# Causal mask of later query tiles moved to the Vector engine; first attention tiles and early second-matmul turns rescheduled

A Trainium2 kernel in raw Bass for eight cores, reviewed for correctness before it was run.

## The reference

~~~python
import numpy as np
import jax
import jax.numpy as jnp
def _softmax(x, axis=-1):
    return jax.nn.softmax(x, axis=axis)
def _gelu(x):
    return jax.nn.gelu(x, approximate=True)
def _silu(x):
    return jax.nn.silu(x)
def _sigmoid(x):
    return jax.nn.sigmoid(x)
def _layernorm(x, axis=-1, eps=1e-5):
    m = jnp.mean(x, axis=axis, keepdims=True)
    v = jnp.var(x, axis=axis, keepdims=True)
    return (x - m) / jnp.sqrt(v + eps)
def _scatter_add(tgt, idx, src, axis=0):
    return tgt.at[idx].add(src)
def _segment_sum(src, seg, n):
    return jax.ops.segment_sum(src, seg, n)
kernel_name = 'mk_prb_d1_jaxref_1024_3d6b6d'
def setup_inputs(seed: int = 0):
    np.random.seed(seed)
    _w = jnp.asarray
    def _L0_attn_setup():
        import jax, jax.numpy as jnp
        import numpy as np
        D_K = 128
        key = jax.random.key(seed)
        ks = jax.random.split(key, 5)
        B, T, D = (4, 2048, 1024)
        scale = 0.02
        return {'x': jax.random.normal(ks[0], (B, T, D), dtype=jnp.float32), 'Wq': jax.random.normal(ks[1], (D, D_K), dtype=jnp.float32) * scale, 'Wk': jax.random.normal(ks[2], (D, D_K), dtype=jnp.float32) * scale, 'Wv': jax.random.normal(ks[3], (D, D_K), dtype=jnp.float32) * scale, 'Wo': jax.random.normal(ks[4], (D_K, D), dtype=jnp.float32) * scale}
    _L0_attn_in = _L0_attn_setup()
    def _L0_ffn_setup():
        import jax, jax.numpy as jnp
        import numpy as np
        B, S, D_MODEL, D_FF = (4, 2048, 1024, 4096)
        def _quantum_transform(hidden, theta, w_real, w_imag):
            imag = w_imag * jnp.sin(theta + hidden * 0.1)
            quantum_phase = jnp.cos(theta) * w_real + jnp.sin(theta) * w_imag
            return hidden + quantum_phase * imag * 0.1
        key = jax.random.key(seed)
        ks = jax.random.split(key, 8)
        return {'x': jax.random.normal(ks[0], (B, S, D_MODEL), dtype=jnp.float32), 'W1': jax.random.normal(ks[1], (D_MODEL, D_FF), dtype=jnp.float32) * (1.0 / np.sqrt(D_MODEL)), 'b1': jnp.zeros((D_FF,), dtype=jnp.float32), 'quantum_phases': jax.random.normal(ks[2], (D_FF,), dtype=jnp.float32) * (2.0 * np.pi), 'quantum_weights_real': jax.random.normal(ks[3], (D_FF,), dtype=jnp.float32) * 0.1, 'quantum_weights_imag': jax.random.normal(ks[4], (D_FF,), dtype=jnp.float32) * 0.1, 'W2': jax.random.normal(ks[5], (D_FF, D_MODEL), dtype=jnp.float32) * (1.0 / np.sqrt(D_FF)), 'b2': jnp.zeros((D_MODEL,), dtype=jnp.float32)}
    _L0_ffn_in = _L0_ffn_setup()
    _d = {
        "L0_attn_x": _L0_attn_in["x"],
        "L0_attn_Wq": _L0_attn_in["Wq"],
        "L0_attn_Wk": _L0_attn_in["Wk"],
        "L0_attn_Wv": _L0_attn_in["Wv"],
        "L0_attn_Wo": _L0_attn_in["Wo"],
        "L0_ffn_W1": _L0_ffn_in["W1"],
        "L0_ffn_b1": _L0_ffn_in["b1"],
        "L0_ffn_quantum_phases": _L0_ffn_in["quantum_phases"],
        "L0_ffn_quantum_weights_real": _L0_ffn_in["quantum_weights_real"],
        "L0_ffn_quantum_weights_imag": _L0_ffn_in["quantum_weights_imag"],
        "L0_ffn_W2": _L0_ffn_in["W2"],
        "L0_ffn_b2": _L0_ffn_in["b2"],
    }
    _x0 = _d["L0_attn_x"]
    _d["L0_attn_x"] = jax.random.normal(jax.random.fold_in(jax.random.key(seed), 1), (16, 2048, 1024), dtype=_x0.dtype)
    del _x0
    return _d
def reference(L0_attn_x, L0_attn_Wq, L0_attn_Wk, L0_attn_Wv, L0_attn_Wo, L0_ffn_W1, L0_ffn_b1, L0_ffn_quantum_phases, L0_ffn_quantum_weights_real, L0_ffn_quantum_weights_imag, L0_ffn_W2, L0_ffn_b2):
    def _L0_attn_ref(x, Wq, Wk, Wv, Wo):
        import jax, jax.numpy as jnp
        import numpy as np
        D_K = 128
        Q = x @ Wq
        K = x @ Wk
        V = x @ Wv
        d_k = Q.shape[-1]
        logits = jnp.einsum('bqd,bkd->bqk', Q, K) * d_k ** (-0.5)
        T = logits.shape[-1]
        causal = jnp.triu(jnp.ones((T, T), dtype=bool), k=1)
        logits = jnp.where(causal, -jnp.inf, logits)
        attn = jax.nn.softmax(logits, axis=-1)
        out = jnp.einsum('bqk,bkd->bqd', attn, V)
        return out @ Wo
    def _L0_ffn_ref(x, W1, b1, quantum_phases, quantum_weights_real, quantum_weights_imag, W2, b2):
        import jax, jax.numpy as jnp
        import numpy as np
        B, S, D_MODEL, D_FF = (4, 2048, 1024, 4096)
        def _quantum_transform(hidden, theta, w_real, w_imag):
            imag = w_imag * jnp.sin(theta + hidden * 0.1)
            quantum_phase = jnp.cos(theta) * w_real + jnp.sin(theta) * w_imag
            return hidden + quantum_phase * imag * 0.1
        hidden = jnp.einsum('bsd,df->bsf', x, W1) + b1
        q = _quantum_transform(hidden, quantum_phases, quantum_weights_real, quantum_weights_imag)
        act = jax.nn.relu(q)
        return jnp.einsum('bsf,fd->bsd', act, W2) + b2
    x = L0_attn_x
    xn = _layernorm(x, axis=-1)
    x = x + _L0_attn_ref(xn, L0_attn_Wq, L0_attn_Wk, L0_attn_Wv, L0_attn_Wo) + _L0_ffn_ref(xn, L0_ffn_W1, L0_ffn_b1, L0_ffn_quantum_phases, L0_ffn_quantum_weights_real, L0_ffn_quantum_weights_imag, L0_ffn_W2, L0_ffn_b2)
    return x
~~~

## The kernel before

This version passed the check below.

~~~python
import math
import numpy as np
import ml_dtypes
from contextlib import ExitStack
import concourse.bass as bass
import concourse.mybir as mybir
from concourse.bass_utils import run_bass_kernel_spmd
F32 = mybir.dt.float32
BF16 = mybir.dt.bfloat16
AF = mybir.ActivationFunctionType
ALU = mybir.AluOpType
AX = mybir.AxisListType
NCORE = 8
T = 2048
D = 1024
DK = 128
DFF = 4096
NSEQ = 2
NTOK = NSEQ * T
NCD = D // 128
NCF = DFF // 128
GT = 256
NG = NTOK // GT
GPS = T // GT
QSCALE = float(DK) ** -0.5
LNEPS = 1e-5
LAG = 5
NRB = 12
XBAR = 4
WARM = 140
RELU_ACT = 16
HEAD = 2
NWIDE = 6
PIECES = (1,) * 20 + (2,) * 6
NPIECE = len(PIECES)
FIRST = [sum(PIECES[:p]) for p in range(NPIECE)]
PIECE_OF = [p for p in range(NPIECE) for _ in range(PIECES[p])]
MAGIC = 1.5 * 2.0 ** 23
PI_HI = 3.140625
PI_LO = math.pi - PI_HI
class Queue:
    def __init__(self, sem):
        self.sem = sem
        self.count = 0
        self.items = []
        self.passed = {}
    def after(self, *tokens):
        for tok in tokens:
            if tok is None:
                continue
            sem, value = tok
            if self.passed.get(sem.name, 0) >= value:
                continue
            self.passed[sem.name] = value
            self.items.append(lambda e, sem=sem, value=value: e.wait_ge(sem, value))
    def do(self, fn):
        self.items.append(fn)
    def mark(self, fn):
        self.count += 1
        self.items.append(lambda e: fn(e).then_inc(self.sem, 1))
        return (self.sem, self.count)
    def run(self, engine):
        for fn in self.items:
            fn(engine)
class Landing:
    def __init__(self, sem):
        self.sem = sem
        self.n = 0
    def start(self, queue, fn):
        self.n += 16
        queue.do(lambda e: fn(e).then_inc(self.sem, 16))
        return (self.sem, self.n)
def build_nc():
    nc = bass.Bass("TRN2", target_bir_lowering=False)
    def dram(name, shape, dt=F32, kind="ExternalInput"):
        return nc.dram_tensor(name, shape, dt, kind=kind).ap()
    x_in = dram("x", [NTOK, D])
    w1 = dram("w1", [D * DFF])
    w2 = dram("w2", [DFF * D])
    wqkv = dram("wqkv", [128, 3 * NCD * DK])
    wo = dram("wo", [DK, D])
    fpar = dram("fpar", [128, 4 * NCF + 8])
    b2rep = dram("b2rep", [128, D])
    maskd = dram("maskd", [128, 128], BF16)
    idn = dram("idn", [128, 128], BF16)
    out = dram("out", [NTOK, D], kind="ExternalOutput")
    with ExitStack() as ctx:
        def sbuf(name, shape, dt=F32):
            return ctx.enter_context(nc.sbuf_tensor(name, shape, dt))
        def psum(name, shape, dt=F32):
            return ctx.enter_context(nc.psum_tensor(name, shape, dt))
        def sem(name):
            return ctx.enter_context(nc.semaphore(name))
        W1_sb = sbuf("W1_sb", [128, NCD * DFF], BF16)
        W2_sb = sbuf("W2_sb", [128, NCF * D], BF16)
        Wqkv_sb = sbuf("Wqkv_sb", [128, 3 * NCD * DK], BF16)
        Wq_sb, Wk_sb, Wv_sb = (Wqkv_sb[:, i * NCD * DK:(i + 1) * NCD * DK]
                               for i in range(3))
        Wo_sb = sbuf("Wo_sb", [128, D], BF16)
        fp_sb = sbuf("fp_sb", [128, 4 * NCF + 8])
        fc_sb = fp_sb[:, 4 * NCF:4 * NCF + 8]
        Rp_sb = sbuf("Rp_sb", [128, NCF])
        ph_sb = sbuf("ph_sb", [128, NCF])
        idn_sb = sbuf("idn_sb", [128, 128], BF16)
        mask_sb = sbuf("mask_sb", [128, 128], BF16)
        X = [sbuf(f"X{i}", [128, D]) for i in range(5)]
        xn_tm = sbuf("xn_tm", [128, D], BF16)
        xn = [sbuf(f"xn{i}", [128, NCD * GT], BF16) for i in range(3)]
        Q_fm = sbuf("Q_fm", [128, GT], BF16)
        K_fm = sbuf("K_fm", [128, T], BF16)
        V_tm = sbuf("V_tm", [128, T], BF16)
        lg = sbuf("lg", [128, T])
        pr = sbuf("pr", [128, T], BF16)
        pT = sbuf("pT", [128, T], BF16)
        diag = sbuf("diag", [128, 128], BF16)
        o_fm = [sbuf(f"o_fm{i}", [128, GT], BF16) for i in range(2)]
        rb = [sbuf(f"rb{i}", [128, GT], BF16) for i in range(NRB)]
        ss = [sbuf(f"ss{i}", [128, GT], BF16) for i in range(2)]
        u2 = [sbuf(f"u2{i}", [128, GT]) for i in range(2)]
        bn = [sbuf(f"bn{i}", [128, 12]) for i in range(2)]
        mv = [sbuf(f"mv{i}", [128, 2]) for i in range(2)]
        rs = [sbuf(f"rs{i}", [128, 2]) for i in range(2)]
        mx = sbuf("mx", [128, 8])
        sm = [sbuf(f"sm{i}", [128, 2]) for i in range(2)]
        psO = [psum(f"psO{i}", [128, 512]) for i in range(4)]
        psW = [psum(f"psW{i}", [128, 512]) for i in range(2)]
        psA = [psum(f"psA{i}", [128, 512]) for i in range(2)]
        pe = Queue(sem("s_pe"))
        dve = Queue(sem("s_dve"))
        act = Queue(sem("s_act"))
        pool = Queue(sem("s_pool"))
        sp = Queue(sem("s_sp"))
        land = lambda name: Landing(sem(name))
        l_const = land("l_const")
        l_idn = land("l_idn")
        l_mask = land("l_mask")
        l_b2 = [land(f"l_b2_{i}") for i in range(5)]
        l_w1 = [land(f"l_w1_{i}") for i in range(NPIECE)]
        l_w2 = [land(f"l_w2_{i}") for i in range(NPIECE)]
        l_wqkv = land("l_wqkv")
        l_xt = land("l_xt")
        l_pt = land("l_pt")
        l_wo = land("l_wo")
        l_x = [land(f"l_x{i}") for i in range(5)]
        l_h = [land(f"l_h{i}") for i in range(4)]
        l_o = [[land(f"l_o{i}{h}") for h in range(2)] for i in range(5)]
        t_x = {}
        def load_x(tile, buf, *free):
            sp.after(*free)
            t_x[tile] = l_x[buf].start(sp, lambda e: e.dma_start(
                X[buf][:], x_in[tile * 128:(tile + 1) * 128, :]))
        t_const = l_const.start(sp, lambda e: e.dma_start(fp_sb[:], fpar))
        t_idn = l_idn.start(act, lambda e: e.dma_start(idn_sb[:], idn))
        t_half = {}
        for tile in range(4):
            t_half[tile] = l_h[tile].start(sp, lambda e, tile=tile: e.dma_start(
                X[tile][:, 0:512], x_in[tile * 128:(tile + 1) * 128, 0:512]))
            t_x[tile] = l_x[tile].start(act, lambda e, tile=tile: e.dma_start(
                X[tile][:, 512:D], x_in[tile * 128:(tile + 1) * 128, 512:D]))
        t_mask = l_mask.start(sp, lambda e: e.dma_start(mask_sb[:], maskd))
        t_w1, t_w2 = {}, {}
        def load_w1(p):
            cols = NCD * PIECES[p] * 128
            src = w1[FIRST[p] * 128 * D:FIRST[p] * 128 * D + 128 * cols].rearrange(
                "(p c) -> p c", p=128)
            dst = W1_sb[:, FIRST[p] * D:FIRST[p] * D + cols]
            t_w1[p] = l_w1[p].start(pool, lambda e: e.dma_start(dst, src))
        def load_w2(p):
            cols = PIECES[p] * D
            src = w2[FIRST[p] * 128 * D:FIRST[p] * 128 * D + 128 * cols].rearrange(
                "(p c) -> p c", p=128)
            dst = W2_sb[:, FIRST[p] * D:FIRST[p] * D + cols]
            t_w2[p] = l_w2[p].start(pool, lambda e: e.dma_start(dst, src))
        def w1_block(c, k):
            p = PIECE_OF[c]
            at = FIRST[p] * D + (k * PIECES[p] + c - FIRST[p]) * 128
            return W1_sb[:, at:at + 128]
        t_ones = dve.mark(lambda e: e.memset(diag[:], 1.0))
        pe.after(t_ones)
        def idle_work(n):
            for _ in range(n):
                pe.do(lambda e: e.matmul(psO[3][:, 0:128], diag[:], diag[:], start=True,
                                         stop=True, skip_group_check=True))
        idle_work(WARM)
        b1c = fp_sb[:, 0:NCF]
        thc = fp_sb[:, NCF:2 * NCF]
        wrc = fp_sb[:, 2 * NCF:3 * NCF]
        wic = fp_sb[:, 3 * NCF:4 * NCF]
        tmp = [lg[:, i * NCF:(i + 1) * NCF] for i in range(6)]
        act.do(lambda e: e.preload_act_table_set("trig_and_small"))
        def angles():
            dve.after(t_const)
            k0 = dve.mark(lambda e: e.tensor_scalar(
                tmp[0], thc, 1.0 / math.pi, MAGIC, ALU.mult, ALU.add))
            dve.after(k0)
            k1 = dve.mark(lambda e: e.tensor_scalar(
                tmp[0], tmp[0], MAGIC, None, ALU.subtract))
            dve.after(k1)
            k2 = dve.mark(lambda e: e.scalar_tensor_tensor(
                tmp[1], tmp[0], -PI_HI, thc, ALU.mult, ALU.add))
            dve.after(k2)
            k3 = dve.mark(lambda e: e.scalar_tensor_tensor(
                tmp[1], tmp[0], -PI_LO, tmp[1], ALU.mult, ALU.add))
            act.after(k3)
            act.do(lambda e: e.activation(tmp[2], tmp[1], AF.Sin))
            t_sc = act.mark(lambda e: e.activation(
                tmp[3], tmp[1], AF.Sin, bias=fc_sb[:, 0:1]))
            return t_sc
        def phases(t_sc):
            dve.after(t_sc)
            k4 = dve.mark(lambda e: e.tensor_tensor(tmp[4], tmp[3], wrc, ALU.mult))
            k5 = dve.mark(lambda e: e.tensor_tensor(tmp[5], tmp[2], wic, ALU.mult))
            dve.after(k5)
            k6 = dve.mark(lambda e: e.tensor_tensor(tmp[4], tmp[4], tmp[5], ALU.add))
            dve.after(k6)
            t_rp = dve.mark(lambda e: e.scalar_tensor_tensor(
                Rp_sb[:], tmp[4], 0.1, wic, ALU.mult, ALU.mult))
            t_ph = dve.mark(lambda e: e.scalar_tensor_tensor(
                ph_sb[:], b1c, 0.1, tmp[1], ALU.mult, ALU.add))
            return t_rp, t_ph
        bank_no = [0]
        bank_free = [None, None]
        def take_bank():
            b = bank_no[0] % 2
            bank_no[0] += 1
            return b, bank_free[b]
        t_xn = {}
        xn_buf = [g % 3 for g in range(NG)]
        t_tm_free = {}
        f1_done = {}
        ln_ix = [0]
        def ln_stats(tile, buf):
            i = ln_ix[0] % 2
            ln_ix[0] += 1
            dve.after(t_half.get(tile, t_x[tile]))
            dve.do(lambda e: e.bn_stats(bn[i][:, 0:6], X[buf][:, 0:512]))
            dve.after(t_x[tile])
            t = dve.mark(lambda e: e.bn_stats(bn[i][:, 6:12], X[buf][:, 512:1024]))
            dve.after(t)
            t = dve.mark(lambda e: e.bn_aggr(mv[i][:], bn[i][:]))
            pool.after(t)
            t = pool.mark(lambda e: e.tensor_scalar(
                rs[i][:, 0:1], mv[i][:, 1:2], LNEPS, None, ALU.add))
            pool.after(t, t_const)
            t = pool.mark(lambda e: e.tensor_tensor(
                rs[i][:, 1:2], rs[i][:, 0:1], fc_sb[:, 1:2], ALU.pow))
            return i, t
        def ln_norm(buf, st, tm, tm_key):
            i, t = st
            dve.after(t, t_tm_free.get(tm_key))
            return dve.mark(lambda e: e.tensor_scalar(
                tm, X[buf][:], mv[i][:, 0:1], rs[i][:, 1:2],
                ALU.subtract, ALU.mult))
        def ln_transpose(tile, tm, tm_key, t_norm, copier):
            g, tt = divmod(tile, 2)
            b, free = take_bank()
            ps = psA[b][:].bitcast(BF16)
            pe.after(t_norm, t_idn, free)
            for k in range(NCD):
                fn = lambda e, k=k: e.transpose(
                    ps[:, k * 128:(k + 1) * 128], tm[:, k * 128:(k + 1) * 128],
                    idn_sb[:])
                if k < NCD - 1:
                    pe.do(fn)
            t = pe.mark(fn)
            t_tm_free[tm_key] = t
            copier.after(t, f1_done[g - 3] if g >= 3 else None)
            dst = xn[xn_buf[g]][:].rearrange("p (k n) -> p k n", k=NCD)[
                :, :, tt * 128:(tt + 1) * 128]
            src = ps.rearrange("p (k n) -> p k n", k=NCD)
            t_xn[g, tt] = bank_free[b] = copier.mark(
                (lambda e: e.copy(dst, src)) if copier is act else
                (lambda e: e.tensor_copy(dst, src)))
        def ln_move(tile, t_norm):
            g, tt = divmod(tile, 2)
            dst = xn[xn_buf[g]][:].rearrange("p (k n) -> p k n", k=NCD)[
                :, :, tt * 128:(tt + 1) * 128]
            sp.after(t_norm, f1_done[g - 3] if g >= 3 else None)
            t_xn[g, tt] = t_tm_free["tm"] = l_xt.start(
                sp, lambda e: e.dma_start_transpose(dst, xn_tm[:]))
        t_q, t_k, t_v = {}, {}, {}
        def qk(g):
            b, free = take_bank()
            xg = xn[xn_buf[g]]
            pe.after(t_xn[g, 0], t_xn[g, 1], t_wqkv, free)
            for col, w in ((0, Wq_sb), (GT, Wk_sb)):
                for k in range(NCD):
                    fn = lambda e, k=k, col=col, w=w: e.matmul(
                        psA[b][:, col:col + GT], w[:, k * DK:(k + 1) * DK],
                        xg[:, k * GT:(k + 1) * GT], start=(k == 0),
                        stop=(k == NCD - 1), skip_group_check=True)
                    if col == 0 or k < NCD - 1:
                        pe.do(fn)
            t = pe.mark(fn)
            pos = (g % GPS) * GT
            act.after(t)
            t_q[g] = act.mark(lambda e: e.activation(
                Q_fm[:], psA[b][:, 0:GT], AF.Copy, scale=QSCALE))
            t_k[g] = bank_free[b] = act.mark(lambda e: e.copy(
                K_fm[:, pos:pos + GT], psA[b][:, GT:2 * GT]))
        def vv(g):
            b, free = take_bank()
            xg = xn[xn_buf[g]]
            pe.after(t_wqkv, free)
            for tt in range(2):
                for k in range(NCD):
                    fn = lambda e, k=k, tt=tt: e.matmul(
                        psA[b][:, tt * 128:(tt + 1) * 128],
                        xg[:, k * GT + tt * 128:k * GT + (tt + 1) * 128],
                        Wv_sb[:, k * DK:(k + 1) * DK], start=(k == 0),
                        stop=(k == NCD - 1), skip_group_check=True)
                    if tt == 0 or k < NCD - 1:
                        pe.do(fn)
            t = pe.mark(fn)
            pos = (g % GPS) * GT
            act.after(t)
            t_v[g] = bank_free[b] = act.mark(lambda e: e.copy(
                V_tm[:, pos:pos + GT], psA[b][:, 0:GT]))
        state = {"exp": None, "pt": None, "pv": None}
        t_max, t_exp, t_diag, t_pt, t_o = {}, {}, {}, {}, {}
        wo_done = {}
        seg_w = lambda J, si: min((J % 16 + 1) * 128 - si * 512, 512)
        n_seg = lambda J: (J % 16) // 4 + 1
        def logits(J, si):
            g, half = divmod(J, 2)
            w = seg_w(J, si)
            last = si == n_seg(J) - 1
            b, free = take_bank()
            pe.after(t_q[g], t_k[g], t_mask, t_idn, free)
            fn = lambda e: e.matmul(
                psA[b][:, 0:w], Q_fm[:, half * 128:(half + 1) * 128],
                K_fm[:, si * 512:si * 512 + w], start=True, stop=not last,
                skip_group_check=True)
            if last:
                pe.do(fn)
                fn = lambda e: e.matmul(
                    psA[b][:, w - 128:w], idn_sb[:], mask_sb[:], start=False,
                    stop=True, skip_group_check=True)
            t = pe.mark(fn)
            dve.after(t, state["exp"])
            t = dve.mark(lambda e: e.tensor_scalar(
                lg[:, si * 512:si * 512 + w], psA[b][:, 0:w], 1.0, None,
                ALU.mult, ALU.max, accum_out=mx[:, si:si + 1]))
            bank_free[b] = t
            if last:
                dve.after(t)
                t_max[J] = dve.mark(lambda e: e.tensor_reduce(
                    mx[:, 4:5], mx[:, 0:si + 1], AX.X, ALU.max, negate=True))
        def expo(J):
            n = (J % 16 + 1) * 128
            act.do(lambda e: e.preload_act_table_set("exp_and_others"))
            act.after(t_max[J], state["pt"])
            state["exp"] = t_exp[J] = act.mark(lambda e: e.activation(
                pr[:, 0:n], lg[:, 0:n], AF.Exp, bias=mx[:, 4:5],
                accum_out=sm[J % 2][:, 0:1]))
            act.do(lambda e: e.preload_act_table_set("trig_and_small"))
            dve.after(t_exp[J])
            t = dve.mark(lambda e: e.reciprocal(sm[J % 2][:, 1:2], sm[J % 2][:, 0:1]))
            if J >= 2 * (XBAR - 1):
                dve.after(t)
                state["exp"] = t_diag[J] = dve.mark(lambda e: e.tensor_scalar(
                    pr[:, 0:n], pr[:, 0:n], sm[J % 2][:, 1:2], None, ALU.mult))
                return
            dve.after(t, state["pt"])
            t_diag[J] = dve.mark(lambda e: e.tensor_scalar(
                diag[:], idn_sb[:], sm[J % 2][:, 1:2], None, ALU.mult))
        def probs_move(J):
            n = (J % 16 + 1) * 128
            dst = pT[:, 0:n].rearrange("p (c q) -> p c q", q=128)
            sp.after(t_diag[J], state["pv"])
            state["pt"] = t_pt[J, n_seg(J) - 1] = l_pt.start(
                sp, lambda e: e.dma_start_transpose(dst, pr[:, 0:n]))
        def probs_t(J, si):
            w = seg_w(J, si)
            b, free = take_bank()
            pe.after(t_diag[J], free)
            for c in range(w // 128):
                fn = lambda e, c=c: e.matmul(
                    psA[b][:, c * 128:(c + 1) * 128],
                    pr[:, si * 512 + c * 128:si * 512 + (c + 1) * 128],
                    diag[:], start=True, stop=True, skip_group_check=True)
                if c < w // 128 - 1:
                    pe.do(fn)
            state["pt"] = t = pe.mark(fn)
            act.after(t)
            t_pt[J, si] = bank_free[b] = act.mark(lambda e: e.copy(
                pT[:, si * 512:si * 512 + w], psA[b][:, 0:w]))
        def weighted(J):
            g, half = divmod(J, 2)
            qi = J % 16
            b, free = take_bank()
            pe.after(t_pt[J, n_seg(J) - 1], t_v[g], free)
            for c in range(qi + 1):
                fn = lambda e, c=c: e.matmul(
                    psA[b][:, 0:128], V_tm[:, c * 128:(c + 1) * 128],
                    pT[:, c * 128:(c + 1) * 128], start=(c == 0),
                    stop=(c == qi), skip_group_check=True)
                if c < qi:
                    pe.do(fn)
            state["pv"] = t = pe.mark(fn)
            act.after(t, wo_done[g - 2] if g >= 2 else None)
            t_o[J] = bank_free[b] = act.mark(lambda e: e.copy(
                o_fm[g % 2][:, half * 128:(half + 1) * 128], psA[b][:, 0:128]))
        passes = [(g, a, b) for a, b in ((0, 6), (6, 12), (12, 18), (18, 25), (25, 32))
                  for g in range(2)]
        passes += [(g, 0, NCF) for g in range(2, NG)]
        units = [(0, c) for c in range(HEAD)]
        for c in range(NCF):
            units.append((1, c))
            if c + HEAD < NCF:
                units.append((0, c + HEAD))
        units += [(g, c) for g in range(2, NG) for c in range(NCF)]
        NU = len(units)
        unit_of = {units[u]: u for u in range(NU)}
        turns = [(unit_of[g, c], c == a, c == b - 1, b == NCF)
                 for g, a, b in passes for c in range(a, b)]
        wide = psW + psO
        wide_ss = [ss[0][:], ss[1][:]] + [
            lg[:, 1536 + 128 * i:1664 + 128 * i].bitcast(BF16) for i in range(NWIDE - 2)]
        rb_free = [(i, None) for i in range(NRB)]
        rb_of, rb_ix = {}, {}
        t_sin, t_stt, t_relu = {}, {}, {}
        bank_out = [None] * 4
        res = {}
        t_res = {}
        def f1(u):
            g, c = units[u]
            xg = xn[xn_buf[g]]
            bank = wide[u] if u < NWIDE else psW[u % 2]
            sines = wide_ss[u] if u < NWIDE else ss[u % 2][:]
            old = u - NWIDE if u < NWIDE + 2 else u - 2
            pe.after(t_w1[PIECE_OF[c]], t_xn[g, 0], t_xn[g, 1], t_stt.get(old))
            for k in range(NCD):
                fn = lambda e, k=k: e.matmul(
                    bank[:, 0:GT], w1_block(c, k), xg[:, k * GT:(k + 1) * GT],
                    start=(k == 0), stop=(k == NCD - 1), skip_group_check=True)
                if k < NCD - 1:
                    pe.do(fn)
            t = pe.mark(fn)
            f1_done[g] = t
            act.after(t, t_ph, t_stt.get(old))
            t_sin[u] = act.mark(lambda e: e.activation(
                sines, bank[:, 0:GT], AF.Sin, scale=0.1, bias=ph_sb[:, c:c + 1]))
            if u >= 1:
                relu(u - 1)
            dve.after(t_sin[u], t_rp, t_relu[u - 2] if 2 <= u < RELU_ACT + 2 else None)
            t_stt[u] = dve.mark(lambda e: e.scalar_tensor_tensor(
                u2[u % 2][:], sines, Rp_sb[:, c:c + 1],
                bank[:, 0:GT], ALU.mult, ALU.add))
        def on_act(u):
            return 4 <= u < RELU_ACT and u % 2 == 0
        def relu(u):
            c = units[u][1]
            i, free = rb_free.pop(0)
            rb_of[u] = rb[i]
            if on_act(u):
                act.after(t_stt[u], free)
                t_relu[u] = act.mark(lambda e: e.activation(
                    rb_of[u][:], u2[u % 2][:], AF.Relu, bias=b1c[:, c:c + 1]))
            else:
                dve.after(t_stt[u], free)
                t_relu[u] = dve.mark(lambda e: e.tensor_scalar(
                    rb_of[u][:], u2[u % 2][:], b1c[:, c:c + 1], 0.0,
                    ALU.add, ALU.max))
            rb_ix[u] = i
        def evict(g, i, done, final):
            tt, h = divmod(i, 2)
            xt = X[res[g][tt]]
            dve.after(done, t_res[g][tt] if final else None)
            partial[g, i] = bank_out[i] = dve.mark(lambda e: e.tensor_tensor(
                xt[:, h * 512:(h + 1) * 512], psO[i][:],
                xt[:, h * 512:(h + 1) * 512], ALU.add))
            return bank_out[i]
        def store(g, i, t):
            tt, h = divmod(i, 2)
            buf = res[g][tt]
            tile = 2 * g + tt
            sp.after(t)
            return l_o[buf][h].start(sp, lambda e: e.dma_start(
                out[tile * 128:(tile + 1) * 128, h * 512:(h + 1) * 512],
                X[buf][:, h * 512:(h + 1) * 512]))
        x_free = []
        partial = {}
        def wo_share(g):
            pe.after(t_wo, t_o[2 * g], t_o[2 * g + 1])
            for i in range(4):
                tt, h = divmod(i, 2)
                fn = lambda e, i=i, tt=tt, h=h: e.matmul(
                    psO[i][:], o_fm[g % 2][:, tt * 128:(tt + 1) * 128],
                    Wo_sb[:, h * 512:(h + 1) * 512], start=False,
                    stop=False, skip_group_check=True)
                if i < 3:
                    pe.do(fn)
            wo_done[g] = pe.mark(fn)
        def f2(ns):
            us = [turns[n][0] for n in ns]
            g = units[us[0]][0]
            first, last, final = turns[ns[0]][1], turns[ns[-1]][2], turns[ns[-1]][3]
            for u in us:
                pe.after(t_relu[u], t_w2[PIECE_OF[units[u][1]]])
            for i in range(4):
                tt, h = divmod(i, 2)
                if first:
                    pe.after(bank_out[i] if ns[0] else t_stt.get(2 + i))
                for u in us:
                    c = units[u][1]
                    fn = lambda e, i=i, tt=tt, h=h, u=u, c=c: e.matmul(
                        psO[i][:], rb_of[u][:, tt * 128:(tt + 1) * 128],
                        W2_sb[:, c * D + h * 512:c * D + (h + 1) * 512],
                        start=first and u == us[0], stop=last and u == us[-1],
                        skip_group_check=True)
                    if u == us[-1] and (last or i == 3):
                        done = pe.mark(fn)
                    else:
                        pe.do(fn)
                if last:
                    t = evict(g, i, done, final)
                    if final:
                        t = store(g, i, t)
                        if h == 1:
                            buf = res[g][tt]
                            x_free.append((buf, (
                                (l_o[buf][0].sem, l_o[buf][0].n), t)))
            for u in us:
                rb_free.append((rb_ix[u], done))
            for fn in after_turn.pop(ns[-1], []):
                fn()
        plan = {}
        after_turn = {}
        def at(slot, fn):
            plan.setdefault(slot, []).append(fn)
        ln_state = {}
        def take_x(tile):
            buf, free = x_free.pop(0)
            load_x(tile, buf, *free)
            return buf
        def plan_ln(g):
            base = 32 * (g - 2)
            a, b = 2 * g, 2 * g + 1
            def load(tile):
                ln_state[tile] = 4 if tile == 4 else take_x(tile)
            def stats(tile):
                ln_state[tile] = (ln_state[tile], ln_stats(tile, ln_state[tile]))
            def norm(tile):
                buf, st = ln_state[tile]
                t = ln_norm(buf, st, xn_tm[:], "tm")
                ln_state[tile] = t
                x_free.append((buf, (t,)))
            def trans(tile):
                if tile >= 2 * XBAR:
                    ln_move(tile, ln_state[tile])
                else:
                    ln_transpose(tile, xn_tm[:], "tm", ln_state[tile], dve)
            if a == 4:
                ln_state[a] = 4
            else:
                at(base + 6, lambda: load(a))
            sa, na, lb, ta, sb, nb, tb = {
                2: (21, 22, 23, 25, 30, 31, 33), 3: (12, 13, 15, 30, 20, 31, 33),
            }.get(g, (10, 15, 15, 18, 22, 26, 27))
            at(base + sa, lambda: stats(a))
            at(base + na, lambda: norm(a))
            at(base + lb, lambda: load(b))
            at(base + ta, lambda: trans(a))
            at(base + sb, lambda: stats(b))
            at(base + nb, lambda: norm(b))
            at(base + tb, lambda: trans(b))
        def usual_lag(slot):
            return 9 if slot < 62 else LAG
        lag = {}
        def plan_tile(J, l0, e0, t0, p0):
            for si in range(n_seg(J)):
                at(l0 + si, lambda si=si: logits(J, si))
                at(t0 + 2 * (si // 2), lambda si=si: probs_t(J, si))
            at(e0, lambda: expo(J))
            at(p0, lambda: weighted(J))
            for slot, less in ((2, 2), (3, 2), (4, 1), (5, 1)):
                lag[e0 + slot] = usual_lag(e0 + slot) - less
        def plan_att(g):
            base = 32 * (g - 1)
            a, b = 2 * g, 2 * g + 1
            at(base + 3, lambda: qk(g))
            at(base + 4, lambda: vv(g))
            for si in range(n_seg(a)):
                at(base + 5 + si, lambda si=si: logits(a, si))
                at(base + (16, 18, 20, 21)[si], lambda si=si: logits(b, si))
            at(base + 10, lambda: expo(a))
            at(base + 22, lambda: expo(b))
            at(base + 11, lambda: probs_move(a))
            at(base + 26, lambda: weighted(a))
            at(base + 28, lambda: probs_move(b))
            at(base + 33, lambda: weighted(b))
            few = 2 if a % 16 >= 4 else 3
            for s, e, left in ((12, 14, few), (14, 17, 3), (17, 19, 4),
                               (24, 26, few), (26, 29, 3), (29, 33, 4)):
                for slot in range(base + s, base + e):
                    lag[slot] = left
        def plan_res(g):
            base = 32 * g
            def load(tt):
                res.setdefault(g, []).append(take_x(2 * g + tt))
            for tt in range(2):
                at(base + 16 + 2 * tt, lambda tt=tt: load(tt))
                at(base + 19 + 2 * tt, lambda tt=tt: add_b2(g, tt, t_x[2 * g + tt]))
            at(base + 14, lambda: wo_share(g))
        def add_b2(g, tt, *ready):
            buf = res[g][tt]
            pool.after(*ready)
            t = l_b2[buf].start(pool, lambda e: e.dma_start(
                X[buf][:], b2rep, accum_op=ALU.add))
            t_res.setdefault(g, []).append(t)
        tms = [(xn_tm[:], "tm"), (pr[:, 0:D], "p0"), (pr[:, D:2 * D], "p1"),
               (lg[:, 1024:1536].bitcast(BF16), "lg")]
        sts, norms = {}, {}
        def norm(tile):
            norms[tile] = ln_norm(tile, sts[tile], *tms[tile])
        def stats(tile):
            sts[tile] = ln_stats(tile, tile)
        t_sc = angles()
        pool.after(t_sc)
        for p in range(4):
            load_w1(p)
        stats(0)
        load_w1(4)
        t_rp, t_ph = phases(t_sc)
        stats(1)
        load_w1(5)
        load_w1(6)
        norm(0)
        norm(1)
        ln_transpose(0, *tms[0], norms[0], act)
        idle_work(8)
        ln_transpose(1, *tms[1], norms[1], act)
        idle_work(10)
        stats(2)
        stats(3)
        norm(2)
        norm(3)
        def load_all(*pieces):
            for which, p in pieces:
                (load_w1 if which == 1 else load_w2)(p)
        load_all((2, 0), (2, 1), (2, 2), (2, 3), (2, 4), (2, 5), (1, 7), (1, 8), (1, 9),
                 (1, 10))
        t_wqkv = l_wqkv.start(pool, lambda e: e.dma_start(Wqkv_sb[:], wqkv))
        load_all((1, 11), (2, 6), (2, 7), (1, 12), (2, 8), (2, 9), (2, 10), (2, 11),
                 (1, 13), (1, 14))
        t_wo = l_wo.start(pool, lambda e: e.dma_start(Wo_sb[:], wo))
        load_all((1, 15), (1, 16), (1, 17), (2, 12), (2, 13), (1, 18), (2, 14), (2, 15),
                 (2, 16), (2, 17), (1, 19), (1, 20), (1, 21), (2, 18), (2, 19), (1, 22),
                 (2, 20), (2, 21), (2, 22), (1, 23), (1, 24), (1, 25), (2, 23), (2, 24),
                 (2, 25))
        at(0, lambda: idle_work(8))
        for tile in (2, 3):
            at(1, lambda tile=tile: ln_transpose(tile, *tms[tile], norms[tile], act))
            at(1, lambda: idle_work(16))
        at(16, lambda: load_x(4, 4, t_stt[14]))
        def first_attention():
            state["exp"] = t_rp
            dve.after(t_tm_free["lg"], t_ph)
            state["pt"] = t_tm_free["p1"]
            act.after(t_tm_free["p0"])
        res[0], res[1] = [0, 1], [2, 3]
        turn_of = {p: sum(b - a for _, a, b in passes[:p]) for p in range(11)}
        for g, p in ((0, 6), (1, 7)):
            after_turn[turn_of[p] + 2] = [lambda g=g: wo_share(g)]
            after_turn[turn_of[p + 1] - 1] = [lambda g=g: [
                add_b2(g, tt, partial[g, 2 * tt], partial[g, 2 * tt + 1])
                for tt in range(2)]]
        for g, slot in ((0, 20), (1, 28), (2, 37)):
            at(slot, lambda g=g: qk(g))
            at(slot + 1, lambda g=g: vv(g))
        at(22, first_attention)
        plan_tile(0, 22, 23, 27, 29)
        plan_tile(1, 24, 27, 31, 32)
        plan_tile(2, 33, 34, 38, 39)
        plan_tile(3, 35, 38, 42, 43)
        plan_tile(4, 40, 43, 47, 50)
        plan_tile(5, 48, 54, 58, 62)
        for slot in range(64):
            lag.setdefault(slot, usual_lag(slot))
        for g in range(2, NG):
            plan_ln(g)
        for g in range(2, NG):
            if g >= XBAR - 1:
                plan_att(g)
            plan_res(g)
        pass_end = [n for n in range(NU) if turns[n][2]]
        end_of = [min(e for e in pass_end if e >= n) for n in range(NU)]
        nxt = 0
        for slot in range(NU + 4):
            if slot < NU:
                f1(slot)
            elif slot == NU:
                relu(NU - 1)
            for fn in plan.pop(slot, []):
                fn()
            while nxt < NU and slot - nxt >= lag.get(slot, LAG):
                end = end_of[nxt]
                ns = [nxt] if nxt < end - 2 else list(range(nxt, end + 1))
                if len(ns) > 1 and slot < end + min(3, lag.get(slot, LAG)):
                    break
                assert all(turns[n][0] < slot for n in ns)
                f2(ns)
                nxt = ns[-1] + 1
        assert nxt == NU and not plan and not after_turn
        for buf in range(5):
            for h in range(2):
                if l_o[buf][h].n:
                    sp.after((l_o[buf][h].sem, l_o[buf][h].n))
        with nc.Block() as block:
            @block.sync
            def _(e):
                sp.run(e)
            @block.gpsimd
            def _(e):
                pool.run(e)
            @block.vector
            def _(e):
                dve.run(e)
            @block.scalar
            def _(e):
                act.run(e)
            @block.tensor
            def _(e):
                pe.run(e)
    return nc
def kernel(L0_attn_x, L0_attn_Wq, L0_attn_Wk, L0_attn_Wv, L0_attn_Wo,
           L0_ffn_W1, L0_ffn_b1, L0_ffn_quantum_phases,
           L0_ffn_quantum_weights_real, L0_ffn_quantum_weights_imag,
           L0_ffn_W2, L0_ffn_b2):
    f32 = lambda a: np.ascontiguousarray(np.asarray(a, dtype=np.float32))
    x = f32(L0_attn_x)
    wq, wk, wv, wo = f32(L0_attn_Wq), f32(L0_attn_Wk), f32(L0_attn_Wv), f32(L0_attn_Wo)
    w1, w2 = f32(L0_ffn_W1), f32(L0_ffn_W2)
    b2 = f32(L0_ffn_b2)
    def by_piece(w, axes):
        return np.concatenate([np.ascontiguousarray(
            w(slice(128 * FIRST[p], 128 * (FIRST[p] + PIECES[p]))).transpose(axes)
        ).reshape(-1) for p in range(NPIECE)])
    w1r = by_piece(lambda f: w1[:, f].reshape(NCD, 128, -1), (1, 0, 2))
    w2r = by_piece(lambda f: w2[f].reshape(-1, 128, D), (1, 0, 2))
    rows = lambda w: w.reshape(NCD, 128, DK).transpose(1, 0, 2).reshape(128, NCD * DK)
    wqkv = np.ascontiguousarray(np.concatenate([rows(wq), rows(wk), rows(wv)], axis=1))
    per_feat = lambda a: f32(a).reshape(NCF, 128).T
    fpar = np.ascontiguousarray(np.concatenate(
        [per_feat(L0_ffn_b1), per_feat(L0_ffn_quantum_phases),
         per_feat(L0_ffn_quantum_weights_real),
         per_feat(L0_ffn_quantum_weights_imag)], axis=1))
    b2rep = np.ascontiguousarray(np.broadcast_to(b2.reshape(1, D), (128, D)))
    maskd = np.where(np.triu(np.ones((128, 128), dtype=bool), k=1),
                     np.float32(-1e9), np.float32(0.0)).astype(ml_dtypes.bfloat16)
    idn = np.eye(128, dtype=ml_dtypes.bfloat16)
    fcst = np.zeros((128, 8), dtype=np.float32)
    fcst[:, 0] = math.pi / 2
    fcst[:, 1] = -0.5
    fpar = np.ascontiguousarray(np.concatenate([fpar, fcst], axis=1))
    nc = build_nc()
    in_maps = []
    for i in range(NCORE):
        xc = np.ascontiguousarray(x[NSEQ * i:NSEQ * (i + 1)].reshape(NTOK, D))
        in_maps.append({
            "x": xc, "w1": w1r, "w2": w2r, "wqkv": wqkv, "wo": wo,
            "fpar": fpar, "b2rep": b2rep, "maskd": maskd, "idn": idn,
        })
    res = run_bass_kernel_spmd(nc, in_maps, core_ids=list(range(NCORE)))
    outs = [r["out"].reshape(NSEQ, T, D) for r in res.results]
    return np.ascontiguousarray(np.concatenate(outs, axis=0))
~~~

## The change

For query tiles from `VMASK = 6` on, the causal mask is no longer accumulated in PSUM by an identity matmul. VectorE adds it to the diagonal 128 columns and takes a separate maximum there, which saves TensorE work. The softmax scaling of the first six tiles becomes its own step, `scale(J)`, one slot after the exponential, so that VectorE does not wait at once on ScalarE. The first six attention tiles are spread evenly over slots 22 to 63, and the lag rules for the early FFN turns are simplified to match.

~~~diff
--- before.py
+++ after.py
@@ -27,8 +27,9 @@
 LAG = 5
 NRB = 12
 XBAR = 4
 WARM = 140
+VMASK = 6
 RELU_ACT = 16
 HEAD = 2
 NWIDE = 6
 PIECES = (1,) * 20 + (2,) * 6
@@ -325,36 +326,53 @@
             g, half = divmod(J, 2)
             w = seg_w(J, si)
             last = si == n_seg(J) - 1
             b, free = take_bank()
+            on_pe = last and J < VMASK
             pe.after(t_q[g], t_k[g], t_mask, t_idn, free)
             fn = lambda e: e.matmul(
                 psA[b][:, 0:w], Q_fm[:, half * 128:(half + 1) * 128],
-                K_fm[:, si * 512:si * 512 + w], start=True, stop=not last,
+                K_fm[:, si * 512:si * 512 + w], start=True, stop=not on_pe,
                 skip_group_check=True)
-            if last:
+            if on_pe:
                 pe.do(fn)
                 fn = lambda e: e.matmul(
                     psA[b][:, w - 128:w], idn_sb[:], mask_sb[:], start=False,
                     stop=True, skip_group_check=True)
             t = pe.mark(fn)
             dve.after(t, state["exp"])
-            t = dve.mark(lambda e: e.tensor_scalar(
-                lg[:, si * 512:si * 512 + w], psA[b][:, 0:w], 1.0, None,
-                ALU.mult, ALU.max, accum_out=mx[:, si:si + 1]))
+            seen = w - 128 if last and not on_pe else w
+            if seen:
+                t = dve.mark(lambda e: e.tensor_scalar(
+                    lg[:, si * 512:si * 512 + seen], psA[b][:, 0:seen], 1.0, None,
+                    ALU.mult, ALU.max, accum_out=mx[:, si:si + 1]))
+            top = si if seen else si - 1
+            if last and not on_pe:
+                top += 1
+                own = lg[:, si * 512 + seen:si * 512 + w]
+                dve.after(t_mask)
+                t = dve.mark(lambda e: e.tensor_tensor(
+                    own, psA[b][:, seen:w], mask_sb[:], ALU.add))
+                dve.after(t)
+                t = dve.mark(lambda e: e.tensor_reduce(
+                    mx[:, top:top + 1], own, AX.X, ALU.max))
             bank_free[b] = t
             if last:
                 dve.after(t)
                 t_max[J] = dve.mark(lambda e: e.tensor_reduce(
-                    mx[:, 4:5], mx[:, 0:si + 1], AX.X, ALU.max, negate=True))
+                    mx[:, 5:6], mx[:, 0:top + 1], AX.X, ALU.max, negate=True))
         def expo(J):
             n = (J % 16 + 1) * 128
             act.do(lambda e: e.preload_act_table_set("exp_and_others"))
             act.after(t_max[J], state["pt"])
             state["exp"] = t_exp[J] = act.mark(lambda e: e.activation(
-                pr[:, 0:n], lg[:, 0:n], AF.Exp, bias=mx[:, 4:5],
+                pr[:, 0:n], lg[:, 0:n], AF.Exp, bias=mx[:, 5:6],
                 accum_out=sm[J % 2][:, 0:1]))
             act.do(lambda e: e.preload_act_table_set("trig_and_small"))
+            if J >= 2 * XBAR - 2:
+                scale(J)
+        def scale(J):
+            n = (J % 16 + 1) * 128
             dve.after(t_exp[J])
             t = dve.mark(lambda e: e.reciprocal(sm[J % 2][:, 1:2], sm[J % 2][:, 0:1]))
             if J >= 2 * (XBAR - 1):
                 dve.after(t)
@@ -555,9 +573,9 @@
                 ln_state[a] = 4
             else:
                 at(base + 6, lambda: load(a))
             sa, na, lb, ta, sb, nb, tb = {
-                2: (21, 22, 23, 25, 30, 31, 33), 3: (12, 13, 15, 30, 20, 31, 33),
+                2: (21, 22, 23, 27, 29, 33, 34), 3: (12, 13, 15, 30, 20, 31, 33),
             }.get(g, (10, 15, 15, 18, 22, 26, 27))
             at(base + sa, lambda: stats(a))
             at(base + na, lambda: norm(a))
             at(base + lb, lambda: load(b))
@@ -572,11 +590,10 @@
             for si in range(n_seg(J)):
                 at(l0 + si, lambda si=si: logits(J, si))
                 at(t0 + 2 * (si // 2), lambda si=si: probs_t(J, si))
             at(e0, lambda: expo(J))
+            at(e0 + 1, lambda: scale(J))
             at(p0, lambda: weighted(J))
-            for slot, less in ((2, 2), (3, 2), (4, 1), (5, 1)):
-                lag[e0 + slot] = usual_lag(e0 + slot) - less
         def plan_att(g):
             base = 32 * (g - 1)
             a, b = 2 * g, 2 * g + 1
             at(base + 3, lambda: qk(g))
@@ -669,14 +686,14 @@
         for g, slot in ((0, 20), (1, 28), (2, 37)):
             at(slot, lambda g=g: qk(g))
             at(slot + 1, lambda g=g: vv(g))
         at(22, first_attention)
-        plan_tile(0, 22, 23, 27, 29)
-        plan_tile(1, 24, 27, 31, 32)
-        plan_tile(2, 33, 34, 38, 39)
-        plan_tile(3, 35, 38, 42, 43)
-        plan_tile(4, 40, 43, 47, 50)
-        plan_tile(5, 48, 54, 58, 62)
+        plan_tile(0, 22, 25, 29, 31)
+        plan_tile(1, 28, 31, 35, 37)
+        plan_tile(2, 34, 37, 41, 42)
+        plan_tile(3, 40, 43, 47, 49)
+        plan_tile(4, 46, 50, 54, 56)
+        plan_tile(5, 53, 57, 61, 63)
         for slot in range(64):
             lag.setdefault(slot, usual_lag(slot))
         for g in range(2, NG):
             plan_ln(g)
@@ -696,9 +713,10 @@
                 fn()
             while nxt < NU and slot - nxt >= lag.get(slot, LAG):
                 end = end_of[nxt]
                 ns = [nxt] if nxt < end - 2 else list(range(nxt, end + 1))
-                if len(ns) > 1 and slot < end + min(3, lag.get(slot, LAG)):
+                if len(ns) > 1 and slot < end + (8 if slot < 62 else
+                                                 min(3, lag.get(slot, LAG))):
                     break
                 assert all(turns[n][0] < slot for n in ns)
                 f2(ns)
                 nxt = ns[-1] + 1
~~~

## The check

The check is the build for the chip, then a run in the instruction-level simulator with its race detector on. The run must end, and the outputs must be finite and agree with the reference within bounds. The ways it can end:

A. it passes
B. a data race: two accesses to the same memory (SBUF, PSUM or DRAM) that nothing orders, a PSUM bank conflict among them
C. a semaphore race: a wait that different increments can meet, or an increment or clear that is not ordered with a wait and can change what the wait sees
D. deadlock or hang: instructions wait on each other for ever, whether the build finds the cycle, the simulator stops, or the run times out
E. NaN or inf turns up in an output or on the way
F. wrong values: finite, but they differ from the reference by more than the check allows
G. a read of memory that was never written or still holds another tile's data, or an access out of bounds
H. the build refuses the kernel: no space, an operand or instruction that the hardware rules do not allow, or a check of the builder such as low-precision accumulation
I. the chip stops the program with an error

## The review, before the run

**Mask on VectorE (J >= 6).**
- With `w == 128`, `seen` is 0 and `top` goes from `si - 1` to `si`. With J%16 = 15, `top` reaches 4, the final reduce reads `mx[:, 0:5]` and writes `mx[:, 5:6]`. The tile has 8 columns, so this fits, and `expo` reads column 5.
- `own` is disjoint from the `tensor_scalar` output. `dve.after(t)` stands between the add and its reduce, and again before the final reduce. `bank_free[b]` is the last of these marks.
- `dve.after(t_mask)` covers the mask load. The add has one PSUM input and one SBUF input. `stop=not on_pe` closes the group. The -1e9 values still become 0 in the exponential. Safe.

**`scale` split.**
- `scale(J)` runs at slots 26, 32, 38, 44, 51, 58. `probs_t(J)` runs at 29, 35, 41, 47, 54, 61.
- So `t_diag[J]` exists before its use, and `state["pt"]` already names the previous tile's reads of `diag` and `pr`.
- `lg` is protected because each `logits(J+1)` is emitted after `expo(J)`: 28 > 25, 34 > 31, 40 > 37, 46 > 43, 53 > 50. Safe.

**Turn grouping.**
- With lag 9 and the `end + 8` rule, about 10 `rb` buffers are outstanding at the worst pop, and `NRB` is 12.
- The unit assertion holds: turn 42 is unit 47, issued at slot 50; turn 56 is unit 61, issued at slot 62.
- `wo_share(0)` follows turn 38 (slot 47), after `weighted(1)` at 37. `wo_share(1)` follows turn 45 (slot 54), after `weighted(3)` at 49. No missing token and no cycle found.

**`plan_ln(2)`.** The second transpose is at slot 34, before `qk(2)` at 37, and `xn_tm` is reused under `t_tm_free`. Safe.

**`Q_fm`: least trust.** There is one `Q_fm` of 256 columns, holding one group's Q. `qk(g)` overwrites it on ScalarE after only `act.after(t)`, where `t` is that group's own projection matmul. Nothing waits explicitly for the previous group's logits. The write is safe only if both `logits(2g-2)` and `logits(2g-1)` stand before `qk(g)` in TensorE program order, since `t` then covers them.

The old plan kept this: `logits(1)` at 24 before `qk(1)` at 28, and `logits(3)` at 35 before `qk(2)` at 37. The new plan moves the logits but leaves `((0, 20), (1, 28), (2, 37))`:

- `plan_tile(1, 28, ...)` puts `logits(1)` in slot 28. `at(28, qk(1))` was registered earlier, so `qk(1)` is emitted first.
- `plan_tile(3, 40, ...)` puts `logits(3)` three slots after `qk(2)`.

Could the bank token order `logits(1)` by accident? Banks alternate: `qk(0)` 0, `vv(0)` 1, `logits(0)` 0, transpose of tile 4 (slot 27) 1, `qk(1)` 0, `logits(1)` 1. Its `free` is therefore VectorE's copy of tile 4's transpose, which precedes slot 28 on that queue. `t_q[0]`, `t_k[0]`, `t_mask` and `t_idn` are all old.

So TensorE's read of `Q_fm[:, 128:256]` has no order against ScalarE's `Q_fm[:]` write, in either direction. The write is released by the last matmul of `qk(1)`, just as TensorE reaches `logits(1)`, so the two are also close in time.

For `logits(3)`, `vv(2)` reuses the bank of `qk(2)` and waits for `t_k[2]`. That read is ordered after the overwrite and takes group 2's Q: wrong values for token tile 3 of each core's first sequence. The race at slot 28 comes earlier in the run and is reported before any comparison of outputs.

Later groups are fine: `logits(5)` at 53 and 54 precedes `qk(3)` at 67, and in `plan_att` the second tile's logits end at base+21, before the next `qk` at base+35.

Chances: A 3, B 86, C 1, D 2, E 1, F 5, G 1, H 1, I 0.

Forecast: B.

## The result

The version failed with a data race.

~~~text
RaceCondition: Single-core race (core 0)
WRITE(Q_fm) without proper synchronization with prior op READ(Q_fm) which is PE instruction #597, but this WRITE is only synchronized with PE instructions through #596.
Prior Instruction I-6237 :  PE Matmult out=[dt.float32@psA1_set:[[512, 128], [1, 256]]] in=[dt.bfloat16@K_fm_set:[[2048, 128], [1, 256]], dt.bfloat16@Q_fm_set+128:[[256, 128], [1, 128]]] start_tensor_calc=True stop_tensor_calc=False tile_size=(128, 128) tile_position=(0, 0) 
Current Instruction I-3827 : ACT Activation out=[dt.bfloat16@Q_fm_set:[[256, 128], [1, 256]]] in=[dt.float32@psA0_set:[[512, 128], [1, 256]], 0, 0.08838834764831845, 0] func=ActivationFunctionType.Copy  update:S[s_act]++1
~~~

## The repair

A later version passed the same check. Against the failing version:

~~~diff
--- before.py
+++ after.py
@@ -683,14 +683,14 @@
             after_turn[turn_of[p + 1] - 1] = [lambda g=g: [
                 add_b2(g, tt, partial[g, 2 * tt], partial[g, 2 * tt + 1])
                 for tt in range(2)]]
-        for g, slot in ((0, 20), (1, 28), (2, 37)):
+        for g, slot in ((0, 20), (1, 28), (2, 41)):
             at(slot, lambda g=g: qk(g))
             at(slot + 1, lambda g=g: vv(g))
         at(22, first_attention)
         plan_tile(0, 22, 25, 29, 31)
-        plan_tile(1, 28, 31, 35, 37)
+        plan_tile(1, 27, 31, 35, 37)
         plan_tile(2, 34, 37, 41, 42)
-        plan_tile(3, 40, 43, 47, 49)
+        plan_tile(3, 39, 43, 47, 49)
         plan_tile(4, 46, 50, 54, 56)
         plan_tile(5, 53, 57, 61, 63)
         for slot in range(64):
~~~

## Which parts matter

Each of these was run through the same check:

- only the part of the repair at lines 686 to 686 (from `for g, slot in ((0, 20), (1, 28), (2, 37)):`) of the failing version: failed with a data race, as before
- only the part of the repair at lines 691 to 693 (from `plan_tile(1, 28, 31, 35, 37)`) of the failing version: passed the check

## Why

**The fault.** There is one `Q_fm`, and it holds the 256 query columns of one group. `qk(g)` overwrites all of it on ScalarE after `act.after(t)`, where `t` is the last matmul of that same `qk(g)`. Nothing waits by name for the previous group's logits. The write is safe only if both logits of the previous group stand before `qk(g)` in TensorE's program order.

The change moved the logits and left `((0, 20), (1, 28), (2, 37))` as it was. `plan_tile(1, 28, 31, 35, 37)` puts `logits(1)` into slot 28, where `at(28, ...)` had already received `qk(1)`. Functions of one slot run in the order of registration, so TensorE gets `qk(1)` first.

**The message.** It fits these two operations.
- The read takes `Q_fm_set+128`, so `half` is 1. It has 256 key columns without an offset, so `si` is 0 and `w` is 256. `stop_tensor_calc=False` means `J < VMASK`. Only J = 1 meets all three.
- The write covers all of `Q_fm` from `psA0`. Counting `take_bank` calls gives bank 0 to `qk(1)` and bank 1 to `logits(1)`, as printed.
- The write is ordered through PE #596, which by this order is the last matmul of `qk(1)`. The read is #597, the next one.

**The repair.** The runs of parts decide. The `plan_tile` lines alone passed; the `qk(2)` line alone failed as before.

`plan_tile(1, 27, 31, 35, 37)` removes the race. `logits(1)` now precedes `qk(1)` on TensorE, so the semaphore value that releases the write also covers the read. This is a real order, not a silenced check. Line 691 without line 693 was not run.

**The second misplacement.** In the failing version `qk(2)` is at 37 and `logits(3)` at 40. `vv(2)`, at 38, takes the bank of `qk(2)` and waits for `t_k[2]`, which follows the write of `Q_fm`. So `logits(3)` reads `Q_fm` after the overwrite, in a fixed order: no race, but group 2's queries for tile 3.

The part that passed keeps this order: `logits(3)` is at 39, still after 37, and `vv(2)` still waits for `t_k[2]`. By the code, that passing version computes tile 3 with the wrong queries, and the comparison did not catch it.

A rough estimate shows how that can be. Q and K entries have a spread near 0.64, so logits spread about 0.4 and the softmax is almost uniform. After `Wo` the change in tile 3 is a few thousandths, beside an `x` of spread 1. The bounds themselves are not shown.

Moving `qk(2)` to 41 puts both logits of group 1 (34 and 39) before it and, by the code, corrects those values. It has no part in the reported race. With `qk(2)` at 41, slot 40 would also have kept the order, so `plan_tile(3, 39, ...)` is not needed for `Q_fm` (not run).

**Not concerned.** The mask on VectorE, `scale(J)` and the turn grouping stand unchanged in the version that passed.

**Not settled.** No run compares tile 3 by itself, so its wrong values rest on the code alone.

## On a chip

Yes: the Trainium skill's architecture overview calls unsynchronised access to the same memory by two engines a real hazard, and here ScalarE may replace tile 1's queries with tile 3's while or before TensorE loads them. The result would depend on timing and could, by an estimate like the one above for tile 3, be a small error; nothing shown names an error report for such an access in SBUF. No run on a chip is shown.

## The review in hindsight

The review was right. The deciding step was to ask what orders the overwrite of the single `Q_fm` against the previous group's reads, and to find only TensorE program order. It then compared old and new slots against the unchanged `qk` list. Registration order within slot 28 and the bank count ruled out accidental protection, and the tool's `psA0`, `psA1`, #596 and #597 agree with that.

One point stayed open in the second finding. The review rightly derived that `logits(3)` reads group 2's Q. It then wrote "The race at slot 28 comes earlier in the run and is reported before any comparison of outputs", which holds but leaves open whether the comparison would catch tile 3. The version with only the `plan_tile` lines keeps that order and passed. An estimate of the attention term's size from `setup_inputs` would have shown that such an error may stay within bounds.

## What to carry to other kernels

When a schedule is retimed, list every single-copy buffer whose reuse rests only on one engine's program order, and check for each that all old readers are still issued before the instruction that releases the overwrite. Two actions in the same slot need their registration order checked as well. A repaired race is not proof of right data: here a version in which, by the code, a tile reads the next group's queries in a fixed order passed both the race detector and the comparison.
